# Layer-norm statistics tail moved to the Pool engine, and the softmax shift chain rebuilt as reductions with a new layout and sign

A Trainium2 kernel in raw Bass, reviewed for correctness before it was run.

## The reference

~~~python
import numpy as np
import jax
import jax.numpy as jnp
def _softmax(x, axis=-1):
    return jax.nn.softmax(x, axis=axis)
def _gelu(x):
    return jax.nn.gelu(x, approximate=True)
def _silu(x):
    return jax.nn.silu(x)
def _sigmoid(x):
    return jax.nn.sigmoid(x)
def _layernorm(x, axis=-1, eps=1e-05):
    m = jnp.mean(x, axis=axis, keepdims=True)
    v = jnp.var(x, axis=axis, keepdims=True)
    return (x - m) / jnp.sqrt(v + eps)
def _scatter_add(tgt, idx, src, axis=0):
    return tgt.at[idx].add(src)
def _segment_sum(src, seg, n):
    return jax.ops.segment_sum(src, seg, n)
kernel_name = 'mk_macaron_d1_jaxref_r8_d4f7f5'
def setup_inputs(seed: int=0):
    np.random.seed(seed)
    _w = jnp.asarray
    def _L0_attn_setup():
        import jax, jax.numpy as jnp
        import numpy as np
        import math
        N_HEADS = 16
        def _rope_cache(seq_len, head_dim, dtype):
            half = head_dim // 2
            inv_freq = 1.0 / 10000.0 ** (jnp.arange(half, dtype=jnp.float32) / half)
            t = jnp.arange(seq_len, dtype=jnp.float32)
            freqs = jnp.einsum('t,f->tf', t, inv_freq)
            cos = jnp.repeat(jnp.cos(freqs), 2, axis=-1).astype(dtype)
            sin = jnp.repeat(jnp.sin(freqs), 2, axis=-1).astype(dtype)
            return (cos, sin)
        def _rotate_half(x):
            x1 = x[..., ::2]
            x2 = x[..., 1::2]
            return jnp.stack((-x2, x1), axis=-1).reshape(x.shape)
        key = jax.random.key(seed)
        ks = jax.random.split(key, 5)
        B, T, D = (2, 256, 256)
        s = 1.0 / math.sqrt(D)
        return {'x': jax.random.normal(ks[0], (B, T, D), dtype=jnp.float32), 'Wq': jax.random.normal(ks[1], (D, D), dtype=jnp.float32) * s, 'Wk': jax.random.normal(ks[2], (D, D), dtype=jnp.float32) * s, 'Wv': jax.random.normal(ks[3], (D, D), dtype=jnp.float32) * s, 'Wo': jax.random.normal(ks[4], (D, D), dtype=jnp.float32) * s}
    _L0_attn_in = _L0_attn_setup()
    def _L0_ffn_setup():
        import jax, jax.numpy as jnp
        import numpy as np
        HIDDEN = 256
        INTER = 704
        B, S = (2, 256)
        def _ternary(key, shape):
            return jax.random.randint(key, shape, -1, 2).astype(jnp.float32)
        key = jax.random.key(seed)
        ks = jax.random.split(key, 7)
        x = jax.random.normal(ks[0], (B, S, HIDDEN), dtype=jnp.float32)
        gate_w = _ternary(ks[1], (INTER, HIDDEN))
        up_w = _ternary(ks[2], (INTER, HIDDEN))
        down_w = _ternary(ks[3], (HIDDEN, INTER))
        gate_s = jax.random.uniform(ks[4], (INTER,), minval=0.01, maxval=0.1, dtype=jnp.float32)
        up_s = jax.random.uniform(ks[5], (INTER,), minval=0.01, maxval=0.1, dtype=jnp.float32)
        down_s = jax.random.uniform(ks[6], (HIDDEN,), minval=0.01, maxval=0.1, dtype=jnp.float32)
        return {'x': x, 'gate_w': gate_w, 'up_w': up_w, 'down_w': down_w, 'gate_s': gate_s, 'up_s': up_s, 'down_s': down_s}
    _L0_ffn_in = _L0_ffn_setup()
    _d = {'L0_attn_x': _L0_attn_in['x'], 'L0_attn_Wq': _L0_attn_in['Wq'], 'L0_attn_Wk': _L0_attn_in['Wk'], 'L0_attn_Wv': _L0_attn_in['Wv'], 'L0_attn_Wo': _L0_attn_in['Wo'], 'L0_ffn_gate_w': _L0_ffn_in['gate_w'], 'L0_ffn_up_w': _L0_ffn_in['up_w'], 'L0_ffn_down_w': _L0_ffn_in['down_w'], 'L0_ffn_gate_s': _L0_ffn_in['gate_s'], 'L0_ffn_up_s': _L0_ffn_in['up_s'], 'L0_ffn_down_s': _L0_ffn_in['down_s']}
    _x0 = _d['L0_attn_x']
    _d['L0_attn_x'] = jax.random.normal(jax.random.fold_in(jax.random.key(seed), 1), (4, 1024, 256), dtype=_x0.dtype)
    del _x0
    return _d
def reference(L0_attn_x, L0_attn_Wq, L0_attn_Wk, L0_attn_Wv, L0_attn_Wo, L0_ffn_gate_w, L0_ffn_up_w, L0_ffn_down_w, L0_ffn_gate_s, L0_ffn_up_s, L0_ffn_down_s):
    def _L0_attn_ref(x, Wq, Wk, Wv, Wo):
        import jax, jax.numpy as jnp
        import numpy as np
        import math
        N_HEADS = 16
        def _rope_cache(seq_len, head_dim, dtype):
            half = head_dim // 2
            inv_freq = 1.0 / 10000.0 ** (jnp.arange(half, dtype=jnp.float32) / half)
            t = jnp.arange(seq_len, dtype=jnp.float32)
            freqs = jnp.einsum('t,f->tf', t, inv_freq)
            cos = jnp.repeat(jnp.cos(freqs), 2, axis=-1).astype(dtype)
            sin = jnp.repeat(jnp.sin(freqs), 2, axis=-1).astype(dtype)
            return (cos, sin)
        def _rotate_half(x):
            x1 = x[..., ::2]
            x2 = x[..., 1::2]
            return jnp.stack((-x2, x1), axis=-1).reshape(x.shape)
        B, T, D = x.shape
        H = N_HEADS
        hd = D // H
        def proj(W):
            return (x @ W.T).reshape(B, T, H, hd).transpose(0, 2, 1, 3)
        q, k, v = (proj(Wq), proj(Wk), proj(Wv))
        cos, sin = _rope_cache(T, hd, x.dtype)
        q = q * cos + _rotate_half(q) * sin
        k = k * cos + _rotate_half(k) * sin
        att = jnp.einsum('bhqd,bhkd->bhqk', q, k) / math.sqrt(hd)
        mask = jnp.triu(jnp.full((T, T), -jnp.inf, dtype=att.dtype), k=1)
        att = jax.nn.softmax(att + mask, axis=-1)
        out = jnp.einsum('bhqk,bhkd->bhqd', att, v)
        out = out.transpose(0, 2, 1, 3).reshape(B, T, D)
        return out @ Wo.T
    def _L0_ffn_ref(x, gate_w, up_w, down_w, gate_s, up_s, down_s):
        import jax, jax.numpy as jnp
        import numpy as np
        HIDDEN = 256
        INTER = 704
        B, S = (2, 256)
        def _ternary(key, shape):
            return jax.random.randint(key, shape, -1, 2).astype(jnp.float32)
        b, s, h = x.shape
        xf = x.reshape(b * s, h)
        g = jnp.einsum('th,ih->ti', xf, gate_w) * gate_s
        u = jnp.einsum('th,ih->ti', xf, up_w) * up_s
        hdn = jax.nn.silu(g) * u
        out = jnp.einsum('ti,hi->th', hdn, down_w) * down_s
        return out.reshape(b, s, -1)
    x = L0_attn_x
    x = x + 0.5 * _L0_ffn_ref(_layernorm(x, axis=-1), L0_ffn_gate_w, L0_ffn_up_w, L0_ffn_down_w, L0_ffn_gate_s, L0_ffn_up_s, L0_ffn_down_s)
    x = x + _L0_attn_ref(_layernorm(x, axis=-1), L0_attn_Wq, L0_attn_Wk, L0_attn_Wv, L0_attn_Wo)
    x = x + 0.5 * _L0_ffn_ref(_layernorm(x, axis=-1), L0_ffn_gate_w, L0_ffn_up_w, L0_ffn_down_w, L0_ffn_gate_s, L0_ffn_up_s, L0_ffn_down_s)
    return x
_drawn_inputs = setup_inputs
def setup_inputs(seed=0):
    import zlib
    import numpy as np
    out = dict(_drawn_inputs(seed))
    spreads = {}
    factors = {}
    for name, (base, spread) in spreads.items():
        noise = np.random.default_rng([zlib.crc32(name.encode()), seed]).standard_normal(out[name].shape)
        drawn = base * np.exp(spread * noise) if base else spread * noise
        out[name] = jnp.asarray(drawn.astype(out[name].dtype))
    for name, factor in factors.items():
        out[name] = (out[name] * factor).astype(out[name].dtype)
    return out
~~~

## The kernel before

This version passed the check below.

Parts that the change does not touch are left out, as marked.

~~~python
from contextlib import ExitStack
import numpy as np
import concourse.bass as bass
from concourse import mybir
from concourse.alu_op_type import AluOpType as ALU
F32 = mybir.dt.float32
F32R = mybir.dt.float32r
BF16 = mybir.dt.bfloat16
I32 = mybir.dt.int32
U16 = mybir.dt.uint16
ACT = mybir.ActivationFunctionType
AX = mybir.AxisListType.X
XY = mybir.AxisListType.XY
P = 128
B, T, D = 4, 1024, 256
H, HD = 16, 16
INTER = 704
NT = B * T // P
BT = T // P
NI = 6
GUW = 2 * INTER
NG = 4
GROUPS = B * NG
EPS = 1e-5
BIG = 1e30
GU_COLS = [(0, 384), (384, 768), (768, 1152), (1152, GUW)]
DN_ROWS = [(0, 3), (3, NI)]
VW = 17 * H
QK, PTN, HSLOTS = 3, 3, 8
TURN_POOL = ()
Q_PARTS, K_PARTS = (0, 0, 1), (0, 1, 0)
# ... lines 32 to 39 left out
def raises(piece):
# ... lines 41 to 43 left out
    if kind == "act_id":
        return [(kind, 16)]
    if kind in INNER:
        some = INNER[kind]
        if kind == "pool_r" and a[0] not in TURN_POOL:
            some = ()
        if kind == "dve_nm" and a[1] == 0:
            some = some[1:]
        return [(s, 1) for s in some] + [(kind, 1)]
    if kind[:4] == "dma_":
        n = 16
        if kind[:6] in DMAS:
            n *= DMAS[kind[:6]]
        return [(kind, n)]
    return [(kind, 1)]
EMPTIES = {"act_exp": "act_out", "act_o": "act_out", "act_v": "act_out", "act_xh": "act_out", "act_qk": "act_out",
           "act_silu": "act_out", "dve_max": "dve_out", "dve_rope": "dve_out", "dve_xl": "dve_out", "dve_h": "dve_out", "dve_t2": "dve_out",
           "dve_xo": "dve_out"}
INNER = {"dve_va": ("dve_bn", "dve_ag"), "dve_nm": ("dve_mn", "dve_nh", "dve_nl"), "pool_r": ("pool_ts", "pool_tc"), "dve_flagint": ("dve_flagsum",)}
DMAS = {"dma_ld": 4, "dma_zw": 3, "dma_nm": 2, "dma_oc": 2, "dma_on": 2, "dma_sp": 2, "dma_w2": 2}
def s_units(gr):
    out = []
    for c2 in range(2):
        for t in range(4 * c2, 4 * c2 + 4):
            for ch in range(c2 + 1):
                for u in ("a",) if ch == c2 and t % 4 < 2 else (0, 1):
                    out.append((gr, t, ch, u))
    return out
def s_width(t, ch):
    return 512 if ch < t // 4 else (t % 4 + 1) * P
def units_of(c2, j):
    return ("a",) if j - 4 * c2 > 1 else (0, 1)
# ... lines 76 to 79 left out
LAG = {"PE": 200, "ACT": 190, "DVE": 150, "POOL": 120, "SP": 1900}
ENGINES = {"pe": "PE", "act": "ACT", "dve": "DVE", "pool": "POOL", "dma": "SP"}
# ... lines 82 to 236 left out
MODE_PLACE, WAIT_NS, DMA_RATE, WINDOW = 1.14, 80, 200.0, 56.5
MODE_NS = {("full", "half"): 170, ("col", "half"): 105, ("half", "full"): 175, ("half", "col"): 117, ("full", "col"): 70, ("col", "full"): 70,
           ("half", "mask"): 23, ("mask", "half"): 82, ("full", "mask"): 186, ("col", "mask"): 126, ("mask", "full"): 214, ("mask", "col"): 145,
           ("mask", "mask"): 103}
RELOAD_NS = 90
MODE_COST = {("full", "half"): 1, ("col", "half"): 1, ("half", "full"): 1, ("half", "col"): 1, ("full", "col"): 1, ("col", "full"): 1}
AHEAD = 4.3
WARM_SPAN, WARM_SHARE, WARM_COLD = 2700.0, 0.59, 10000.0
BUSY = {"full": 0.92, "half": 0.85, "mask": 0.75, "col": 0.95}
FILL = {"full": "full", "half": "half", "mask": "half", "col": "half"}
ARRAY = {"full": "full", "half": "half", "mask": "half", "col": "col"}
URGE = {"pe_s": (12, 12, 12, 12, 4, 0, 0), "pe_st": (12, 12, 8, 8, 0, 0, 0)}
QUOTA = {"pe_s": 5, "pe_st": 5}
def x_ready(who, c):
    if who == "f1":
        return [("dma_x00",), ("dma_x02",)] if c == 0 else [(f"dma_x{c}",)]
# ... lines 253 to 263 left out
PT_USES = 10
# ... lines 265 to 270 left out
def timetable():
    p = Timetable()
    add = p.add
    F = 16.4
    f1 = [12 + F * c + (8 if c else 0) for c in range(9)]
    G = 27.5
    at0 = f1[8] + 4
    A = [at0 + G * gr for gr in range(GROUPS + 2)]
# ... lines 279 to 287 left out
                for m in range(6):
                    add(-100 + n, 600, f"dma_wc{m}", after=[(f"dma_rg{m}" if m < 4 else f"dma_rd{m - 4}",)], size=0.24e6)
                    n += 1
        add(-101, 100, "act_id")
    def x_pass(who, c, at):
        p.ring(*(("XA", 1) if (who, c // 2) == ("a", 0) else ("X", 2)), (who, c))
        p.ring("ST", 2, (who, c))
        p.ring("XN", 1, (who, c))
        st, xn, x = p.prior["ST", (who, c)], p.prior["XN", (who, c)], p.prior["XA" if (who, c // 2) == ("a", 0) else "X", (who, c)]
        add(at, 1900, "dve_va", who, c, after=x_ready(who, c) + ([("act_xn",) + st] if st else []))
        add(at, 1070, "pool_rs", who, c, after=[("dve_va", who, c)])
        add(at, 110, "dve_nb", who, c, after=[("pool_rs", who, c)])
        add(at + 2, 4 * 491, "act_xn", who, c, after=[("dve_nb", who, c)] + ([("pe_xT",) + xn + (1,)] if xn else []))
        for kt in range(2):
            add(at + 4, 400, "pe_xT", who, c, kt, after=[("act_xn", who, c), ("act_id",)] + (x_users(*x) if x else []), room=(1,))
            add(at + 5, act_ns(512), "act_xh", who, c, kt, after=[("pe_xT", who, c, kt)] + (x_users(*x) if x else []))
            add(at + 5, dve_ns(512), "dve_xl", who, c, kt, after=[("act_xh", who, c, kt)], empties=[("pe_xT", who, c, kt)])
    def x_in(who, c):
        return [(s, who, c, kt) for kt in range(2) for s in ("act_xh", "dve_xl")]
    def weights():
        for m, n in enumerate((0, 1, 2, 3, 4, 5)):
            cols = 768 if n != 3 else 512
            add(-50 + m, dve_ns(cols), "dve_flag", n, after=[(f"dma_rg{n}" if n < 4 else f"dma_rd{n - 4}",)])
        add(-20, 100, "dve_flags", after=[("dve_flag", n) for n in range(6)])
        add(-20, 100, "pe_flag", after=[("dve_flags",), ("pool_const",)], room=(1,))
        add(-20, 400, "dve_flagint", after=[("pe_flag",)], empties=[("pe_flag",)])
        add(-20, 1000, "pe_branch", after=[("dve_flagint",)])
        for n, cols in (("q", 1536), ("o", 512)):
            add(f1[1] - 2, act_ns(cols), "act_wh", n, after=[("dma_r" + n,)])
# ... lines 317 to 522 left out
def macaron(nc, x_in, wgu, wd, wqkv, wo, gsc, usc, dsc, ident_in, cos_in, sin_in, mask_in, out):
    ctx = ExitStack()
    with ctx:
# ... lines 526 to 540 left out
        psum = ctx.enter_context(nc.psum_tensor("psum", [P, 8, 512], F32))
        X = place("X", [P, NT, D])
        IDT = place("IDT", [P, P])
        COS = place("COS", [P, T])
        SIN = place("SIN", [P, T])
        DS = place("DS", [P, D])
        GS = place("GS", [P, NI])
        US = place("US", [P, NI])
        EB = place("EB", [P, 2, P], BF16)
        MB = place("MB", [P, P + 64], BF16)
        CST = place("CST", [P, 8])
        NH, ONE, FS = CST[:, 0:4], CST[:, 4:5], CST[0:1, 5:6]
        FL = place("FL", [P, 16])
        FLAG = place("FLAG", [1, 2], I32)
        ST, MV = ([place(f"{n}{i}", [P, 4, s]) for i in range(2)] for n, s in (("ST", 6), ("MV", 2)))
        ROW = place("ROW", [P, 2, 3, 4])
        VE, RS, NB = ([ROW[:, i, n, :] for i in range(2)] for n in range(3))
        NP = [place(f"NP{i}", [P, 2, BT, 4]) for i in range(2)]
        NM = [place(f"NM{i}", [P, 2, 2, 2, 2, 4], F32R) for i in range(2)]
        NMT = [place(f"NMT{i}", [P, 32]) for i in range(2)]
        SU, RC = ([place(f"{n}{i}", [P, 16]) for i in range(2)] for n in ("SU", "RC"))
        ONES = place("ONES", [2, 32], F32R)
        WOH = place("WOH", [P, 2, D], F32R)
        WOL = place("WOL", [P, 2, D], F32R)
        XN = place("XN", [P, 4, D])
        XH = [place(f"XH{i}", [P, 2, 512], F32R) for i in range(2)]
        XL = [place(f"XL{i}", [P, 2, 512], F32R) for i in range(2)]
        w2 = cursor[0]
        WQH = place("WQH", [P, 2, 768], F32R)
        WQL = place("WQL", [P, 2, 768], F32R)
        raw = cursor[0]
        TR = place("TR", [P, 4, 512])
        ZH = place("ZH", [P, 2, 512], F32R)
        ZL = place("ZL", [P, 2, 512], F32R)
        V0 = place("V0", [P, BT * VW + 16])
        qk0 = cursor[0]
        Q = [place("Q0", [P, 2, T], F32R)]
        K = [place("K0", [P, 2, T], F32R)]
# ... lines 579 to 586 left out
        V = [V0, V1]
# ... lines 588 to 590 left out
        OP, _ = lay(oc_at, *((f"{n}{i}", [P, 512], F32R) for i in range(4) for n in ("OL", "OH")))
# ... lines 592 to 610 left out
        ZD = nc.dram_tensor("zd", (B, 2, 3, 2, 8, H, T), F32, kind="Internal").ap()
        NMD = nc.dram_tensor("nmd", (2, 32, P), F32, kind="Internal").ap()
        OD = nc.dram_tensor("od", (2, P, 512), F32, kind="Internal").ap()
        RD_ = nc.dram_tensor("rd_", (2, 4, 512), F32, kind="Internal").ap()
        WGD = nc.dram_tensor("wgd", (P, 2, GUW), F32, kind="Internal").ap()
        WDD = nc.dram_tensor("wdd", (P, NI, D), F32, kind="Internal").ap()
# ... lines 617 to 625 left out
        for name in ("PE", "ACT", "DVE", "POOL", "SP"):
            for piece in plan.order[name]:
                for signal, by in raises(piece):
                    sem = EMPTIES.get(signal, signal)
                    if sem not in sems:
                        sems[sem] = ctx.enter_context(nc.semaphore(sem))
# ... lines 632 to 634 left out
        S = sems | {signal: sems[sem] for signal, sem in EMPTIES.items() if sem in sems}
        def bank(*use):
            return psum[:, plan.bank[use][0], :]
        def pair(*use):
            return bank(*use).rearrange("p (a n) -> p a n", a=2)
        def x_ring(who, c):
# ... lines 641 to 675 left out
                e.wait_ge("dma_w2")
            else:
                e.wait_ge(f"dma_wc{gu_part(col)}")
        def h_lanes(i):
            return (slice(0, P), slice(0, P)) if i < NI - 1 else (slice(0, 64), slice(64, P))
        def pt_view(gr, c2, j):
            s, off = pt_slot_of(c2, j)
            w = 512 - e_skip(c2, j)
            return PT[(PT_USES * gr + s) % PTN][:, 4 * off:4 * off + 4 * w].rearrange("p (h n) -> p h n", h=4)
        def shift_parts(gr, c2, part):
            return NM[gr % 2][:, c2, :, part, :, :].rearrange("p a b t -> p t a b")
        def tensor_program(e, todo, general):
            tn = nc.tensor
            def take(piece):
                for was in sorted(emptied.get(piece, ()), key=lambda was: -done[was]):
                    e.wait_ge(*was)
            def three(dst, terms, last):
                for m, (x, w) in enumerate(terms):
                    ins = tn.matmul(dst, x, w, start=(m == 0), stop=(m == len(terms) - 1))
                ins.then_inc(S[last], 1)
            for piece in todo:
                kind, a = piece[0], piece[1:]
                if kind == "pe_warm":
                    e.wait_ge("act_id")
                    take(piece)
                    r = slice(0, P if plan.mode[piece] == "full" else 64)
                    tn.matmul(bank(*piece)[:, 0:P], IDT[r, :], IDT[r, :], start=True, stop=True)
                elif kind == "pe_xT":
                    who, c, kt = a
                    e.wait_ge("act_id")
                    e.wait_ge("act_xn", who, c)
                    take(piece)
                    for i in range(4):
                        ins = tn.transpose(bank(*piece)[:, i * P:(i + 1) * P], XN[:, i, kt * P:(kt + 1) * P], IDT[:, :])
                    ins.then_inc(S["pe_xT"], 1)
                elif kind in ("pe_g", "pe_u"):
                    ph, c, i = a
# ... lines 713 to 717 left out
                    for kt in range(2):
                        wait_x_in(e, who, c, kt)
                        w = WG[ph][:, kt, col:col + P]
                        for m, part in enumerate((XH, XL)):
                            x = part[k][:, kt, :]
                            ins = tn.matmul(bank(*piece), f32(w) if general else w, f32(x) if general else x,
                                            start=(kt + m == 0), stop=(kt + m == 2))
                    ins.then_inc(S[kind], 1)
                elif kind == "pe_flag":
                    e.wait_ge("dve_flags")
                    e.wait_ge("pool_const")
                    take(piece)
                    tn.matmul(bank(*piece)[0:1, 0:6], ONE, FL[:, 8:14], start=True, stop=True).then_inc(S["pe_flag"], 1)
                elif kind == "pe_dn":
                    ph, c, pr, tt = a
# ... lines 733 to 746 left out
                    for n, (part, i) in enumerate(terms):
                        h, w = part[:, rows], WD[ph][:, i, :]
                        ins = tn.matmul(dst, f32(h) if general else h, f32(w) if general else w, start=(n == 0), stop=(n == len(terms) - 1))
                    ins.then_inc(S["pe_dn"], 1)
                elif kind == "pe_qk":
                    b, cc, w, ab = a
# ... lines 753 to 772 left out
                elif kind == "pe_s":
                    gr, t, ch, u = a
                    k, c2 = gr % QK, t // 4
                    n, diag = s_width(t, ch), ch == c2
                    e.wait_ge(*ld(gr, ch))
                    e.wait_ge(*ld(gr, c2))
                    e.wait_ge("act_mk")
# ... lines 780 to 786 left out
                    for half in range(2 if diag else 0):
                        for hh in range(2):
# ... lines 789 to 795 left out
                            ins = tn.matmul(dst, EB[r, half, :], m, start=False, stop=(half == 1))
                    ins.then_inc(S["pe_s"], 1)
                elif kind == "pe_st":
                    gr, c2, j, u = a
# ... lines 800 to 806 left out
                    for p in ((0, 1) if u == "a" else (u,)):
                        for hh in range(2):
                            r = slice(64 * hh, 64 * hh + 50)
                            dst = pair(*piece, hh)[:, p, :] if u == "a" else bank(*piece, hh)[:, base:512]
                            ins = tn.matmul(dst, K[k][r, p, j * P:(j + 1) * P], Q[k][r, p, 512 * c2 + base:512 * c2 + 512], start=True, stop=True)
                    ins.then_inc(S["pe_st"], 1)
                elif kind == "pe_pv":
                    gr, c2, jj = a
# ... lines 815 to 817 left out
                    for j in (2 * jj, 2 * jj + 1):
# ... lines 819 to 825 left out
                        for h in (3, 2, 1, 0):
                            col = VW * j + 17 * (4 * g + h)
                            ins = tn.matmul(bank(*piece)[32 * h:32 * h + 32, skip:512], V[b % 2][:, col:col + 32], pt_view(gr, c2, j)[:, h, :],
                                            start=(j == 0), stop=(j == 4 * c2 + 3))
                    ins.then_inc(S["pe_pv"], 1)
                elif kind == "pe_o":
                    b, t = a
# ... lines 833 to 844 left out
        def scalar_program(e):
            sc = nc.scalar
            for piece in plan.order["ACT"]:
# ... lines 848 to 850 left out
                elif kind == "act_wh":
                    n = a[0]
                    e.wait_ge(f"dma_r{n}")
                    src, dst = (RQ, WQH) if n == "q" else (RO, WOH)
                    sc.activation(dst[:, :, :], src[:, :, :], ACT.Copy).then_inc(S["act_wh"], 1)
                elif kind == "act_mk":
                    e.wait_ge("dma_mk")
                    sc.activation(EB[:, :, :], MK[:, 0:256].rearrange("p (a n) -> p a n", a=2), ACT.Copy)
                    sc.activation(MB[:, :], MK[:, 256:448], ACT.Copy).then_inc(S["act_mk"], 1)
                elif kind == "act_xn":
                    who, c = a
                    k = slot["ST", (who, c)]
                    was = prior["XN", (who, c)]
                    e.wait_ge("dve_nb", who, c)
                    if was:
                        e.wait_ge("pe_xT", *was, 1)
                    for i in range(4):
                        ins = sc.activation(XN[:, i, :], X[:, tile_of(who, c, i), :], ACT.Identity,
                                            bias=NB[k][:, i:i + 1], scale=RS[k][:, i:i + 1])
                    ins.then_inc(S["act_xn"], 1)
                elif kind == "act_xh":
                    who, c, kt = a
                    e.wait_ge("pe_xT", *a)
                    wait_x_rows(e, who, c)
                    sc.activation(XH[x_slot(who, c)][:, kt, :], bank("pe_xT", *a), ACT.Copy).then_inc(S["act_xh"], 1)
                elif kind == "act_silu":
                    ph, c, i = a
# ... lines 878 to 884 left out
                    elif ph == 2:
                        e.wait_ge("pe_st", GROUPS - 1, 1, 7, "a")
                    sc.activation(G[ph][slot[f"Gf{ph}", a]][ul, :], bank(*gate)[gl, :], ACT.Silu, scale=GS[gl, i:i + 1]).then_inc(S["act_silu"], 1)
                elif kind == "act_hh":
                    ph, c, i = a
# ... lines 890 to 894 left out
                    elif ph == 2:
                        e.wait_ge("pe_st", GROUPS - 2, 1, 7, "a")
                    sc.activation(HH[ph][slot[f"hf{ph}", a]][ul, :], HF[ph][slot[f"Gf{ph}", a]][ul, :], ACT.Copy).then_inc(S["act_hh"], 1)
                elif kind == "act_zh":
                    b, cc, w = a
                    was = prior["T", a]
                    e.wait_ge("pool_r", *a)
                    if was:
                        e.wait_ge("dma_zw", *was)
# ... lines 904 to 919 left out
                elif kind == "act_exp":
# ... lines 921 to 930 left out
                    else:
                        src, dst = bank("pe_st", *a)[:, skip:512], pt_view(gr, c2, j)[:, 2 * hh + u, :]
                    sc.activation(dst, src, ACT.Exp, scale=0.25).then_inc(S["act_exp"], 1)
                elif kind == "act_o":
                    gr, c2 = a
# ... lines 936 to 946 left out
        def vector_program(e):
            ve = nc.vector
            for piece in plan.order["DVE"]:
                kind, a = piece[0], piece[1:]
                if kind == "dve_va":
                    who, c = a
                    k = slot["ST", a]
                    was = prior["ST", a]
                    for ready in x_ready(who, c):
                        e.wait_ge(*ready)
                    if was:
                        e.wait_ge("act_xn", *was)
                    for i in range(4):
                        ins = ve.bn_stats(ST[k][:, i, :], X[:, tile_of(who, c, i), :])
                    ins.then_inc(S["dve_bn"], 1)
                    e.wait_ge("dve_bn", *a)
                    for i in range(4):
                        ins = ve.bn_aggr(MV[k][:, i, :], ST[k][:, i, :])
                    ins.then_inc(S["dve_ag"], 1)
                    e.wait_ge("dve_ag", *a)
                    ve.tensor_scalar(VE[k], MV[k][:, :, 1], EPS, None, ALU.add).then_inc(S["dve_va"], 1)
                elif kind == "dve_nb":
                    who, c = a
                    k = slot["ST", a]
                    e.wait_ge("pool_rs", *a)
                    ve.scalar_tensor_tensor(NB[k], MV[k][:, :, 0], -1.0, RS[k], ALU.mult, ALU.mult).then_inc(S["dve_nb"], 1)
                elif kind == "dve_xl":
                    who, c, kt = a
                    e.wait_ge("act_xh", *a)
                    k = x_slot(who, c)
                    ve.tensor_tensor(XL[k][:, kt, :], bank("pe_xT", *a), f32(XH[k][:, kt, :]), ALU.subtract).then_inc(S["dve_xl"], 1)
                elif kind == "dve_flag":
                    n = a[0]
                    e.wait_ge(f"dma_rg{n}" if n < 4 else f"dma_rd{n - 4}")
                    words = RG[:, :, slice(*GU_COLS[n])] if n < 4 else RD[:, slice(*DN_ROWS[n - 4]), :]
                    low = words.bitcast(U16).rearrange("p a (n s) -> p a n s", s=2)[:, :, :, 0]
                    ve.tensor_reduce(out=FL[:, n:n + 1], in_=low, axis=XY, op=ALU.max).then_inc(S["dve_flag"], 1)
                elif kind == "dve_flags":
                    for n in range(6):
                        e.wait_ge("dve_flag", n)
                    ve.tensor_scalar(FL[:, 8:14], FL[:, 0:6], 0.0, None, ALU.not_equal).then_inc(S["dve_flags"], 1)
                elif kind == "dve_flagint":
                    e.wait_ge("pe_flag")
                    ve.tensor_reduce(out=FS, in_=bank("pe_flag")[0:1, 0:6], axis=AX, op=ALU.add).then_inc(S["dve_flagsum"], 1)
                    e.wait_ge("dve_flagsum")
                    ve.tensor_copy(FLAG[0:1, 0:1], FS).then_inc(S["dve_flagint"], 1)
                elif kind == "dve_h":
                    ph, c, i = a
# ... lines 995 to 1002 left out
                    ve.scalar_tensor_tensor(HF[ph][k][ul, :], bank("pe_u", *a)[ul, :], US[ul, i:i + 1], G[ph][k][ul, :],
                                            ALU.mult, ALU.mult).then_inc(S["dve_h"], 1)
                elif kind == "dve_hl":
                    ph, c, i = a
                    _, ul = h_lanes(i)
                    s = slot[f"hf{ph}", a]
                    e.wait_ge("act_hh", *a)
                    ve.tensor_tensor(HH[ph][s][0:64, :], HF[ph][slot[f"Gf{ph}", a]][ul, :], f32(HH[ph][s][ul, :]), ALU.subtract).then_inc(S["dve_hl"], 1)
                elif kind == "dve_t2":
                    ph, c, pr = a
# ... lines 1013 to 1020 left out
                    ve.scalar_tensor_tensor(T2[ph][slot["T2" + who, a]][:, :].rearrange("p (a n) -> p a n", a=2),
                                            bank("pe_dn", ph, c, pr, 0).rearrange("p (a n) -> p a n", a=2), 0.5,
                                            DS[:, :].unsqueeze(1).broadcast_to([P, 2, D]), ALU.mult, ALU.mult).then_inc(S["dve_t2"], 1)
                elif kind == "dve_rope":
                    b, cc, w = a
# ... lines 1026 to 1033 left out
                        wait_weights(e)
                    for ab in range(2):
                        e.wait_ge("pe_qk", *a, ab)
                        ps = bank("pe_qk", *a, ab)
                        ve.tensor_tensor(TR[:, ab, :], ps, COS[:, n], ALU.mult)
                        ins = ve.tensor_tensor(TR[:, 3 - ab, :], ps, SIN[:, n], ALU.mult)
                    ins.then_inc(S["dve_rope"], 1)
                elif kind == "dve_max":
                    gr, t, ch, u, hh = a
                    n, sel = s_width(t, ch), 0 if ch == t // 4 else 1
                    e.wait_ge("pe_s", gr, t, ch, u)
                    if gr >= 2:
                        e.wait_ge("dve_nm", gr - 2, 1)
                    acc = NP[gr % 2][:, sel, t, :]
                    if u == "a":
                        acc, src = acc[:, 2 * hh:2 * hh + 2], pair("pe_s", *a)[:, :, 0:n]
                    else:
                        acc, src = acc[:, 2 * hh + u:2 * hh + u + 1], bank("pe_s", *a)[:, 0:n]
                    ve.tensor_reduce(out=acc, in_=src, axis=AX, op=ALU.max, negate=True).then_inc(S["dve_max"], 1)
                elif kind == "dve_nm":
                    gr, c2 = a
                    t = slice(4 * c2, 4 * c2 + 4)
                    np_ = NP[gr % 2]
                    for unit in s_units(gr):
                        for hh in range(2 if unit[1] // 4 == c2 else 0):
                            e.wait_ge("dve_max", *unit, hh)
                    if c2:
                        ve.tensor_tensor(np_[:, 0, t, :], np_[:, 0, t, :], np_[:, 1, t, :], ALU.min).then_inc(S["dve_mn"], 1)
                        e.wait_ge("dve_mn", *a)
                    src = np_[:, 0, t, :].rearrange("p t (a b) -> p t a b", a=2)
                    ve.tensor_copy(shift_parts(gr, c2, 0), src).then_inc(S["dve_nh"], 1)
                    e.wait_ge("dve_nh", *a)
                    ve.tensor_tensor(shift_parts(gr, c2, 1), src, f32(shift_parts(gr, c2, 0)), ALU.subtract).then_inc(S["dve_nl"], 1)
                    e.wait_ge("dve_nl", *a)
                    if gr:
                        e.wait_ge(*turn_of("nw", gr - 1, c2))
                    both = f32(NM[gr % 2][:, c2, :, :, :, :]).rearrange("p a b c t -> p (a b c t)")
                    ve.transpose(NMT[c2][:, :], both).then_inc(S["dve_nm"], 1)
                elif kind == "dve_rc":
                    gr, c2 = a
                    e.wait_ge(*turn_of("rs", gr, c2))
                    if gr:
                        e.wait_ge(*turn_of("rw", gr - 1, c2))
                    ve.reciprocal(RC[c2][:, :], SU[c2][:, :]).then_inc(S["dve_rc"], 1)
                elif kind == "dve_xo":
                    b, pr = a
                    tt = BT * b + 2 * pr
                    e.wait_ge("pe_o", b, 2 * pr + 1)
                    ve.tensor_tensor(X[:, tt:tt + 2, :], bank("pe_o", b, 2 * pr).rearrange("p (a n) -> p a n", a=2), X[:, tt:tt + 2, :],
                                     ALU.add).then_inc(S["dve_xo"], 1)
        def gpsimd_program(e):
            gp_ = nc.gpsimd
            for piece in plan.order["POOL"]:
                kind, a = piece[0], piece[1:]
                if kind == "pool_const":
                    gp_.memset(NH, -0.5)
                    gp_.memset(f32(ONES[:, :]), 1.0)
                    gp_.memset(ONE, 1.0).then_inc(S["pool_const"], 1)
                elif kind == "pool_rs":
                    who, c = a
                    k = slot["ST", a]
                    e.wait_ge("dve_va", *a)
                    e.wait_ge("pool_const")
                    gp_.tensor_tensor(RS[k], VE[k], NH, ALU.pow).then_inc(S["pool_rs"], 1)
                elif kind == "pool_wl":
                    n = a[0]
                    e.wait_ge("act_wh", n)
                    src, hi, lo = (RQ, WQH, WQL) if n == "q" else (RO, WOH, WOL)
                    gp_.tensor_tensor(lo[:, :, :], src[:, :, :], f32(hi[:, :, :]), ALU.subtract).then_inc(S["pool_wl"], 1)
                elif kind == "pool_hl":
                    ph, c, i = a
                    s = slot[f"hf{ph}", a]
                    e.wait_ge("act_hh", *a)
                    gp_.tensor_tensor(HL[ph][s][:, :], HF[ph][slot[f"Gf{ph}", a]][:, :], f32(HH[ph][s][:, :]), ALU.subtract).then_inc(S["pool_hl"], 1)
                elif kind == "pool_x":
                    ph, c, pr = a
                    t = 4 * c + 2 * pr
                    e.wait_ge("dve_t2", *a)
                    e.wait_ge("act_xn", f"f{ph}", c)
                    gp_.tensor_tensor(X[:, t:t + 2, :], X[:, t:t + 2, :], T2[ph][slot[f"T2f{ph}", a]][:, :].rearrange("p (a n) -> p a n", a=2),
                                      ALU.add).then_inc(S["pool_x"], 1)
                elif kind == "pool_v1":
                    i = a[0]
                    if i:
                        wait_ffn1(e)
                    gp_.memset(V[i][:, :], 1.0).then_inc(S["pool_v1"], 1)
                elif kind == "pool_r":
                    b, cc, w = a
                    n = slice(512 * cc, 512 * cc + 512)
                    if b in TURN_POOL:
# ... lines 1124 to 1127 left out
                        gp_.tensor_tensor(TR[:, 2, :], TR[:, 1, :], SIN[:, n], ALU.mult)
                        gp_.tensor_tensor(TR[:, 3, :], TR[:, 0, :], SIN[:, n], ALU.mult).then_inc(S["pool_ts"], 1)
                        e.wait_ge("pool_ts", *a)
                        gp_.tensor_tensor(TR[:, 0, :], TR[:, 0, :], COS[:, n], ALU.mult)
                        gp_.tensor_tensor(TR[:, 1, :], TR[:, 1, :], COS[:, n], ALU.mult).then_inc(S["pool_tc"], 1)
                        e.wait_ge("pool_tc", *a)
                    else:
                        e.wait_ge("dve_rope", *a)
                    gp_.tensor_tensor(TR[:, 0, :], TR[:, 0, :], TR[:, 2, :], ALU.subtract)
                    gp_.tensor_tensor(TR[:, 1, :], TR[:, 1, :], TR[:, 3, :], ALU.add).then_inc(S["pool_r"], 1)
                elif kind == "pool_zl":
                    was = prior["T", a]
                    e.wait_ge("act_zh", *a)
                    if was:
                        e.wait_ge("dma_zw", *was)
                    gp_.tensor_tensor(ZL[:, :, :], TR[:, 0:2, :], f32(ZH[:, :, :]), ALU.subtract).then_inc(S["pool_zl"], 1)
                elif kind == "pool_mask":
                    gr, c2, j = a
# ... lines 1146 to 1151 left out
                elif kind == "pool_on":
# ... lines 1153 to 1155 left out
                    n = 2 * (2 * gp + c2)
                    gp_.tensor_tensor(OC[n][:, :], OC[n][:, :], OC[n + 1][:, :], ALU.mult).then_inc(S["pool_on"], 1)
                elif kind == "pool_ll":
                    b, gp, c2 = a
                    e.wait_ge("act_lh", *a)
                    n = 2 * (2 * gp + c2)
                    gp_.tensor_tensor(OP[n][:, :], OC[n][:, :], f32(OP[n + 1][:, :]), ALU.subtract).then_inc(S["pool_ll"], 1)
        def sync_program(e):
            sy = nc.sync
            for piece in plan.order["SP"]:
# ... lines 1166 to 1180 left out
                elif name == "ds":
                    sy.dma_start(DS[:, :], dsc.unsqueeze(0).broadcast_to([P, D])).then_inc(sem, 16)
                elif name in ("gs", "us"):
                    dst, src = (GS, gsc) if name == "gs" else (US, usc)
                    sy.dma_start(dst[:, :], src).then_inc(sem, 16)
                elif name in ("cos", "sin"):
                    dst, src = (COS, cos_in) if name == "cos" else (SIN, sin_in)
                    sy.dma_start(dst[:, :], src).then_inc(sem, 16)
                elif name == "mk":
                    sy.dma_start(MK[:, :], mask_in).then_inc(sem, 16)
# ... lines 1191 to 1214 left out
                elif name[:2] == "on":
                    k = int(name[2])
                    wait_qk_buffer(e, k)
                    e.wait_ge("pool_const")
                    src = f32(ONES[:, :]).unsqueeze(1).broadcast_to([2, 64, 32])
                    for hh in range(2):
                        dst = f32(K[k][64 * hh + 48:64 * hh + 50, :, :]).rearrange("r p (a n) -> r (p a) n", n=32)
                        sy.dma_start(dst, src).then_inc(sem, 16)
                elif name == "zw":
                    b, cc, w = a
                    e.wait_ge("act_zh", *a)
                    e.wait_ge("pool_zl", *a)
                    for s in range(3):
                        src = (ZH, ZL)[(Q_PARTS, K_PARTS)[w][s]]
                        dst = ZD[b, w, s].rearrange("a d h n -> (d h) a n")[:, :, 512 * cc:512 * cc + 512]
                        sy.dma_start(dst, f32(src[:, :, :])).then_inc(sem, 16)
                elif name[:2] == "ld":
                    gr, cc = a
# ... lines 1233 to 1236 left out
                    for w, dst in enumerate((Q, K)):
                        src = ZD[b, w].rearrange("s a d h n -> (s a d) h n")
                        for hh in range(2):
                            h0 = 4 * g + 2 * hh
                            sy.dma_start(f32(dst[gr % QK][64 * hh:64 * hh + 48, :, 512 * cc:512 * cc + 512]),
                                         src[:, h0:h0 + 2, 512 * cc:512 * cc + 512]).then_inc(sem, 16)
                elif name[:2] == "nw":
                    gr, c2 = a
                    e.wait_ge("dve_nm", *a)
                    if gr:
                        e.wait_ge(*turn_of("nm", gr - 1, c2))
                    sy.dma_start(NMD[c2].rearrange("r (k n) -> k r n", k=4), NMT[c2][:, :]).then_inc(sem, 16)
                elif name[:2] == "nm":
                    gr, c2 = a
                    e.wait_ge(*turn_of("nw", gr, c2))
                    wait_qk_buffer(e, gr)
                    for hh in range(2):
                        src = NMD[c2, 16 * hh:16 * hh + 16, :].rearrange("(a b t) q -> a b (t q)", a=2, b=2)
                        sy.dma_start(f32(Q[gr % QK][64 * hh + 48:64 * hh + 50, :, 512 * c2:512 * c2 + 512]), src).then_inc(sem, 16)
                elif name[:2] == "ow":
                    gr, c2 = a
                    e.wait_ge("act_o", *a)
                    if gr:
                        e.wait_ge(*turn_of("oc", gr - 1, c2))
                    sy.dma_start(OD[c2], OS[c2][:, :]).then_inc(sem, 16)
                elif name[:2] == "rs":
                    gr, c2 = a
                    e.wait_ge(*turn_of("ow", gr, c2))
                    if gr:
                        e.wait_ge("dve_rc", gr - 1, c2)
                    src = OD[c2].rearrange("(h r) q -> h r q", h=4)[:, HD, :].rearrange("h (a n) -> h a n", n=16)
                    sy.dma_start(SU[c2][:, :], src).then_inc(sem, 16)
                elif name[:2] == "rw":
                    gr, c2 = a
# ... lines 1271 to 1274 left out
                elif name[:2] == "oc":
# ... lines 1276 to 1285 left out
                    r = slice(64 * (g % 2), 64 * (g % 2) + 64)
                    sy.dma_start(oc[r, :], src[:, 0:HD, :]).then_inc(sem, 16)
                    sy.dma_start(sc_[r, :], RD_[c2].unsqueeze(1).broadcast_to([4, HD, 512])).then_inc(sem, 16)
                elif name == "out":
                    c, pr = a
# ... lines 1291 to 1312 left out
        def _(eng):
# ... lines 1314 to 1316 left out
            tensor_program(pe, todo[:cut], True)
            pe.wait_ge("dve_flagint")
            flag = nc.tensor.alloc_register("general")
            nc.tensor.reg_load(flag, FLAG[0:1, 0:1])
# ... lines 1321 to 1332 left out
def kernel(**inputs):
# ... lines 1334 to 1375 left out
    args = [nc.dram_tensor(n, v.shape, mybir.dt.from_np(v.dtype), kind="ExternalInput").ap() for n, v in arrays.items()]
    out = nc.dram_tensor("out", (B, T, D), F32, kind="ExternalOutput").ap()
# ... lines 1378 to 1381 left out
~~~

## The change

The change takes small two-port and two-input instructions off the Vector engine. After `bn_aggr`, Pool now adds epsilon, raises to -0.5 and forms the negated mean times the reciprocal deviation, so `dve_nb` disappears. The running maxima are written directly in the order the transpose needs. The shift is split into high and low parts by two `tensor_reduce` calls, with the high part stored positive and its row of `ONES` set to -1.

~~~diff
--- before.py
+++ after.py
@@ -58,9 +58,9 @@
     return [(kind, 1)]
 EMPTIES = {"act_exp": "act_out", "act_o": "act_out", "act_v": "act_out", "act_xh": "act_out", "act_qk": "act_out",
            "act_silu": "act_out", "dve_max": "dve_out", "dve_rope": "dve_out", "dve_xl": "dve_out", "dve_h": "dve_out", "dve_t2": "dve_out",
            "dve_xo": "dve_out"}
-INNER = {"dve_va": ("dve_bn", "dve_ag"), "dve_nm": ("dve_mn", "dve_nh", "dve_nl"), "pool_r": ("pool_ts", "pool_tc"), "dve_flagint": ("dve_flagsum",)}
+INNER = {"pool_const": ("pool_ones",), "dve_va": ("dve_bn",), "pool_rs": ("pool_va", "pool_pw"), "dve_nm": ("dve_mn", "dve_nh", "dve_nl"), "pool_r": ("pool_ts", "pool_tc"), "dve_flagint": ("dve_flagsum",)}
 DMAS = {"dma_ld": 4, "dma_zw": 3, "dma_nm": 2, "dma_oc": 2, "dma_on": 2, "dma_sp": 2, "dma_w2": 2}
 def s_units(gr):
     out = []
     for c2 in range(2):
@@ -293,12 +293,11 @@
         p.ring(*(("XA", 1) if (who, c // 2) == ("a", 0) else ("X", 2)), (who, c))
         p.ring("ST", 2, (who, c))
         p.ring("XN", 1, (who, c))
         st, xn, x = p.prior["ST", (who, c)], p.prior["XN", (who, c)], p.prior["XA" if (who, c // 2) == ("a", 0) else "X", (who, c)]
-        add(at, 1900, "dve_va", who, c, after=x_ready(who, c) + ([("act_xn",) + st] if st else []))
-        add(at, 1070, "pool_rs", who, c, after=[("dve_va", who, c)])
-        add(at, 110, "dve_nb", who, c, after=[("pool_rs", who, c)])
-        add(at + 2, 4 * 491, "act_xn", who, c, after=[("dve_nb", who, c)] + ([("pe_xT",) + xn + (1,)] if xn else []))
+        add(at, 1750, "dve_va", who, c, after=x_ready(who, c) + ([("act_xn",) + st] if st else []))
+        add(at, 1400, "pool_rs", who, c, after=[("dve_va", who, c)])
+        add(at + 2, 4 * 491, "act_xn", who, c, after=[("pool_rs", who, c)] + ([("pe_xT",) + xn + (1,)] if xn else []))
         for kt in range(2):
             add(at + 4, 400, "pe_xT", who, c, kt, after=[("act_xn", who, c), ("act_id",)] + (x_users(*x) if x else []), room=(1,))
             add(at + 5, act_ns(512), "act_xh", who, c, kt, after=[("pe_xT", who, c, kt)] + (x_users(*x) if x else []))
             add(at + 5, dve_ns(512), "dve_xl", who, c, kt, after=[("act_xh", who, c, kt)], empties=[("pe_xT", who, c, kt)])
@@ -554,10 +553,10 @@
         FLAG = place("FLAG", [1, 2], I32)
         ST, MV = ([place(f"{n}{i}", [P, 4, s]) for i in range(2)] for n, s in (("ST", 6), ("MV", 2)))
         ROW = place("ROW", [P, 2, 3, 4])
         VE, RS, NB = ([ROW[:, i, n, :] for i in range(2)] for n in range(3))
-        NP = [place(f"NP{i}", [P, 2, BT, 4]) for i in range(2)]
-        NM = [place(f"NM{i}", [P, 2, 2, 2, 2, 4], F32R) for i in range(2)]
+        NP = [place(f"NP{i}", [P, 2, 16]) for i in range(2)]
+        SH = [place(f"SH{i}", [P, 2, 3, 16], F32R) for i in range(2)]
         NMT = [place(f"NMT{i}", [P, 32]) for i in range(2)]
         SU, RC = ([place(f"{n}{i}", [P, 16]) for i in range(2)] for n in ("SU", "RC"))
         ONES = place("ONES", [2, 32], F32R)
         WOH = place("WOH", [P, 2, D], F32R)
@@ -681,10 +680,12 @@
         def pt_view(gr, c2, j):
             s, off = pt_slot_of(c2, j)
             w = 512 - e_skip(c2, j)
             return PT[(PT_USES * gr + s) % PTN][:, 4 * off:4 * off + 4 * w].rearrange("p (h n) -> p h n", h=4)
-        def shift_parts(gr, c2, part):
-            return NM[gr % 2][:, c2, :, part, :, :].rearrange("p a b t -> p t a b")
+        def maxima_of(gr, t, ch):
+            if t < 4:
+                return f32(SH[gr % 2][:, 0, 0, :]).rearrange("p (a b t) -> p a b t", a=2, b=2)[:, :, :, t]
+            return NP[gr % 2][:, ch, :].rearrange("p (a b t) -> p a b t", a=2, b=2)[:, :, :, t - 4]
         def tensor_program(e, todo, general):
             tn = nc.tensor
             def take(piece):
                 for was in sorted(emptied.get(piece, ()), key=lambda was: -done[was]):
@@ -860,9 +861,9 @@
                 elif kind == "act_xn":
                     who, c = a
                     k = slot["ST", (who, c)]
                     was = prior["XN", (who, c)]
-                    e.wait_ge("dve_nb", who, c)
+                    e.wait_ge("pool_rs", who, c)
                     if was:
                         e.wait_ge("pe_xT", *was, 1)
                     for i in range(4):
                         ins = sc.activation(XN[:, i, :], X[:, tile_of(who, c, i), :], ACT.Identity,
@@ -961,16 +962,9 @@
                     ins.then_inc(S["dve_bn"], 1)
                     e.wait_ge("dve_bn", *a)
                     for i in range(4):
                         ins = ve.bn_aggr(MV[k][:, i, :], ST[k][:, i, :])
-                    ins.then_inc(S["dve_ag"], 1)
-                    e.wait_ge("dve_ag", *a)
-                    ve.tensor_scalar(VE[k], MV[k][:, :, 1], EPS, None, ALU.add).then_inc(S["dve_va"], 1)
-                elif kind == "dve_nb":
-                    who, c = a
-                    k = slot["ST", a]
-                    e.wait_ge("pool_rs", *a)
-                    ve.scalar_tensor_tensor(NB[k], MV[k][:, :, 0], -1.0, RS[k], ALU.mult, ALU.mult).then_inc(S["dve_nb"], 1)
+                    ins.then_inc(S["dve_va"], 1)
                 elif kind == "dve_xl":
                     who, c, kt = a
                     e.wait_ge("act_xh", *a)
                     k = x_slot(who, c)
@@ -1039,37 +1033,34 @@
                         ins = ve.tensor_tensor(TR[:, 3 - ab, :], ps, SIN[:, n], ALU.mult)
                     ins.then_inc(S["dve_rope"], 1)
                 elif kind == "dve_max":
                     gr, t, ch, u, hh = a
-                    n, sel = s_width(t, ch), 0 if ch == t // 4 else 1
+                    n = s_width(t, ch)
                     e.wait_ge("pe_s", gr, t, ch, u)
                     if gr >= 2:
                         e.wait_ge("dve_nm", gr - 2, 1)
-                    acc = NP[gr % 2][:, sel, t, :]
+                    acc = maxima_of(gr, t, ch)[:, hh, :]
                     if u == "a":
-                        acc, src = acc[:, 2 * hh:2 * hh + 2], pair("pe_s", *a)[:, :, 0:n]
+                        src = pair("pe_s", *a)[:, :, 0:n]
                     else:
-                        acc, src = acc[:, 2 * hh + u:2 * hh + u + 1], bank("pe_s", *a)[:, 0:n]
+                        acc, src = acc[:, u:u + 1], bank("pe_s", *a)[:, 0:n]
                     ve.tensor_reduce(out=acc, in_=src, axis=AX, op=ALU.max, negate=True).then_inc(S["dve_max"], 1)
                 elif kind == "dve_nm":
                     gr, c2 = a
-                    t = slice(4 * c2, 4 * c2 + 4)
-                    np_ = NP[gr % 2]
+                    sh = SH[gr % 2][:, c2, :, :]
                     for unit in s_units(gr):
                         for hh in range(2 if unit[1] // 4 == c2 else 0):
                             e.wait_ge("dve_max", *unit, hh)
                     if c2:
-                        ve.tensor_tensor(np_[:, 0, t, :], np_[:, 0, t, :], np_[:, 1, t, :], ALU.min).then_inc(S["dve_mn"], 1)
+                        ve.tensor_reduce(out=f32(sh[:, 0, :]), in_=NP[gr % 2][:, :, :].rearrange("p s n -> p n s"), axis=AX, op=ALU.min).then_inc(S["dve_mn"], 1)
                         e.wait_ge("dve_mn", *a)
-                    src = np_[:, 0, t, :].rearrange("p t (a b) -> p t a b", a=2)
-                    ve.tensor_copy(shift_parts(gr, c2, 0), src).then_inc(S["dve_nh"], 1)
+                    ve.tensor_reduce(out=sh[:, 1, :], in_=f32(sh[:, 0, :]).unsqueeze(2), axis=AX, op=ALU.max, negate=True).then_inc(S["dve_nh"], 1)
                     e.wait_ge("dve_nh", *a)
-                    ve.tensor_tensor(shift_parts(gr, c2, 1), src, f32(shift_parts(gr, c2, 0)), ALU.subtract).then_inc(S["dve_nl"], 1)
+                    ve.tensor_reduce(out=f32(sh[:, 2, :]), in_=f32(sh[:, 0:2, :]).rearrange("p s n -> p n s"), axis=AX, op=ALU.add).then_inc(S["dve_nl"], 1)
                     e.wait_ge("dve_nl", *a)
                     if gr:
                         e.wait_ge(*turn_of("nw", gr - 1, c2))
-                    both = f32(NM[gr % 2][:, c2, :, :, :, :]).rearrange("p a b c t -> p (a b c t)")
-                    ve.transpose(NMT[c2][:, :], both).then_inc(S["dve_nm"], 1)
+                    ve.transpose(NMT[c2][:, :], f32(sh[:, 1:3, :]).rearrange("p s n -> p (s n)")).then_inc(S["dve_nm"], 1)
                 elif kind == "dve_rc":
                     gr, c2 = a
                     e.wait_ge(*turn_of("rs", gr, c2))
                     if gr:
@@ -1086,16 +1077,23 @@
             for piece in plan.order["POOL"]:
                 kind, a = piece[0], piece[1:]
                 if kind == "pool_const":
                     gp_.memset(NH, -0.5)
-                    gp_.memset(f32(ONES[:, :]), 1.0)
+                    gp_.memset(f32(ONES[:, :]), 1.0).then_inc(S["pool_ones"], 1)
+                    e.wait_ge("pool_ones")
+                    gp_.memset(f32(ONES[0:1, :]), -1.0)
                     gp_.memset(ONE, 1.0).then_inc(S["pool_const"], 1)
                 elif kind == "pool_rs":
                     who, c = a
                     k = slot["ST", a]
                     e.wait_ge("dve_va", *a)
                     e.wait_ge("pool_const")
-                    gp_.tensor_tensor(RS[k], VE[k], NH, ALU.pow).then_inc(S["pool_rs"], 1)
+                    gp_.tensor_scalar(VE[k], MV[k][:, :, 1], EPS, None, ALU.add).then_inc(S["pool_va"], 1)
+                    e.wait_ge("pool_va", *a)
+                    gp_.tensor_scalar(NB[k], MV[k][:, :, 0], -1.0, None, ALU.mult)
+                    gp_.tensor_tensor(RS[k], VE[k], NH, ALU.pow).then_inc(S["pool_pw"], 1)
+                    e.wait_ge("pool_pw", *a)
+                    gp_.tensor_tensor(NB[k], NB[k], RS[k], ALU.mult).then_inc(S["pool_rs"], 1)
                 elif kind == "pool_wl":
                     n = a[0]
                     e.wait_ge("act_wh", n)
                     src, hi, lo = (RQ, WQH, WQL) if n == "q" else (RO, WOH, WOL)
@@ -1250,9 +1248,9 @@
                     gr, c2 = a
                     e.wait_ge(*turn_of("nw", gr, c2))
                     wait_qk_buffer(e, gr)
                     for hh in range(2):
-                        src = NMD[c2, 16 * hh:16 * hh + 16, :].rearrange("(a b t) q -> a b (t q)", a=2, b=2)
+                        src = NMD[c2].rearrange("(s a b t) q -> a s b (t q)", s=2, a=2, b=2)[hh]
                         sy.dma_start(f32(Q[gr % QK][64 * hh + 48:64 * hh + 50, :, 512 * c2:512 * c2 + 512]), src).then_inc(sem, 16)
                 elif name[:2] == "ow":
                     gr, c2 = a
                     e.wait_ge("act_o", *a)
~~~

## The check

The check is the build for the chip, then a run in the instruction-level simulator with its race detector on. The run must end, and the outputs must be finite and agree with the reference within bounds. The ways it can end:

A. it passes
B. a data race: two accesses to the same memory (SBUF, PSUM or DRAM) that nothing orders, a PSUM bank conflict among them
C. a semaphore race: a wait that different increments can meet, or an increment or clear that is not ordered with a wait and can change what the wait sees
D. deadlock or hang: instructions wait on each other for ever, whether the build finds the cycle, the simulator stops, or the run times out
E. NaN or inf turns up in an output or on the way
F. wrong values: finite, but they differ from the reference by more than the check allows
G. a read of memory that was never written or still holds another tile's data, or an access out of bounds
H. the build refuses the kernel: no space, an operand or instruction that the hardware rules do not allow, or a check of the builder such as low-precision accumulation
I. the chip stops the program with an error

## The review, before the run

**Layer-norm chain.**
- `dve_va` now ends on the last `bn_aggr`. Pool waits for it before reading `MV[k]`.
- `VE[k]` is read by the power only after `e.wait_ge("pool_va", *a)`.
- The first write of `NB[k]` carries no increment, but the `RS` power issued after it does. The final product waits on `pool_pw`. `pool_const` already relied on this: `NH` is written two memsets before the signalled one and read by Pool afterwards.
- `act_xn` waits on `pool_rs`, raised by Pool's last instruction, so both `RS` and `NB` are covered.

**Reuse of MV, VE, RS and NB.** The ring has two slots. The next `dve_va` on a slot waits `act_xn` of the previous user. That piece waited `pool_rs`, which follows every Pool read of `MV`. Pool's later writes to `NB` and `RS` follow the new `dve_va`, so ACT's old reads are ordered too.

**Semaphore counts.**
- `INNER` lists `pool_ones`, `pool_va` and `pool_pw`, each raised once per piece. `dve_ag` is gone from both the table and the code.
- The special case in `raises` tests `kind == "pool_r"`, so it does not catch `pool_rs`.
- `dve_mn` is still raised only for `c2 == 1`, matching `some[1:]`.
- The net cost is one extra semaphore.

**Order in the plan.** `pool_rs` follows `dve_va`, and `act_xn` follows `pool_rs`. The new inner waits are on Pool's own earlier instructions. No cycle appears.

**Maxima.**
- For `t < 4` only `ch = 0` exists, and the result goes straight to `SH[:, 0, 0, :]`, 16 values.
- For `t >= 4`, `NP[:, ch, :]` gets 2 × 16 values. `s_units` covers both pairs, either as "a" or as 0 and 1, and `hh` covers the halves. Every element is written before it is read.
- `dve_max` waits `dve_nm(gr-2, 1)`, later on DVE than `dve_nm(gr-2, 0)`. That protects both `SH` and `NP`.

**Shift algebra.**
- Part 0 is -max, part 1 is h = round(max), and part 2 is -max + h.
- K row 48 is -1 and row 49 is +1, so the product adds -h + (-max + h) = -max.
- The low part is no longer rounded on write, but it is an exact short residual.
- Any leftover error is constant per query and cancels against the softmax denominator.

**Layout.**
- The transposed row index is 16s + 8a + 4b + t, with a = `hh`.
- The load uses `"(s a b t) q -> a s b (t q)"` and `[hh]`, giving [2, 2, 512] at offset 1024·hh. This matches two Q partitions, two pairs and 512 columns.
- `t` and `q` still merge, with strides 128 and 1. The DMA count stays 2.

**ONES.** The second memset overlaps the first and waits `pool_ones`. It starts at partition 0. The `on` DMAs wait `pool_const`, which is raised after it. Row 0 of the source lands on K row 48 in each half.

**Space.** The old `NP` and `NM` took 2·256 + 2·256 bytes per partition. The new `NP` and `SH` take 2·128 + 2·384. Both total 1024, so later addresses do not move.

**Numerics.** `NB` = (-mean)·rs and `RS` = (var + eps)^-0.5 are the same formulas. The Trainium skill's GPSIMD Engine Reference says its ordinary elementwise path computes in fp32.

**Least trusted place.** This is `ve.tensor_reduce(out=sh[:, 1, :], in_=f32(sh[:, 0, :]).unsqueeze(2), ...)`, which reduces an axis of length 1 into a float32r output. The builder could object to the dtype, or a size-1 dimension could be dropped. The operator is `max`, not an accumulation, and the element is four bytes. The `add` reduction writes through an `f32` view. The shapes [P, 16, 1] and [P, 16] are consistent. A smaller risk is a leftover use of `NM` or `dve_nb` in omitted lines.

Chances: A 0.81, B 0.04, C 0.01, D 0.03, E 0.01, F 0.03, G 0.01, H 0.05, I 0.01.

Forecast: A

## The result

The version passed the check. It also gave the right result on a Trainium2 chip.

## Which parts matter

Each of these was run through the same check:

- the change without its part at lines 1090 to 1254 (from `gp_.memset(f32(ONES[:, :]), 1.0)`) of the kernel before: read memory that it had not written, or went out of bounds ("RuntimeError: Attempt to read data for sbuf tensor ROW_65 (id: 22) accessed memory that's uninitialized")

## Why

The change moves two duties, the epsilon add and the `NB` product, from DVE to Pool, and gives the shift a new layout and sign. Each move holds because writer and reader were changed together.

**Statistics on Pool.** `dve_va` now ends with `bn_aggr` and `ins.then_inc(S["dve_va"], 1)`, so nothing on DVE writes `VE` any more. Pool fills it with `gp_.tensor_scalar(VE[k], MV[k][:, :, 1], EPS, None, ALU.add).then_inc(S["pool_va"], 1)` and waits `pool_va` before the power.

The run with a part left out decides this point. Without the Pool part, the simulator reported a read of uninitialised memory in `ROW_65`. `VE`, `RS` and `NB` are all views of `ROW`. With the old Pool code and the new DVE code, the first read in that chain is the power reading `VE`, which nobody had written. The message names only `ROW`, so that it was `VE` is an inference.

**`NB` in two steps.** The first `NB` write carries no increment. Pool issues it before the power, and the product waits `pool_pw`, the power's completion. Every instruction here covers the same partitions, so of the data that Pool wrote, each Q7 core reads only what it wrote itself. The Trainium skill's GPSIMD Engine Reference puts the hazard between consecutive Pool instructions where a different core wrote the partitions. ACT waits `pool_rs`, raised by the last product, so `RS` and `NB` are both ready. Raising `pool_rs` on the power instead would have let ACT read a half-made `NB` (not run).

**Reuse of a slot.** The next `dve_va` on a slot waits `e.wait_ge("act_xn", *was)`. ACT's `act_xn` had itself waited `pool_rs`, so Pool's reads of `MV` and ACT's reads of `RS` and `NB` are over.

**Maxima.** For `t < 4`, `maxima_of` points into `SH[:, 0, 0, :]`. For `t >= 4` it points into `NP[:, ch, :]`, and the `ALU.min` reduction over both `ch` rows fills `SH[:, 1, 0, :]`. `s_units` visits every `t`, `ch` and pair, so all 16 columns are written. The wait on `dve_nm` of `gr - 2` protects the next use.

**Sign and layout.** Part 1 is h, the rounded maximum, and part 2 is -max + h. Transposed rows are numbered 16s + 8a + 4b + t, and `"(s a b t) q -> a s b (t q)"` with `[hh]` puts h on Q row 48 and the remainder on row 49. `ONES[0:1, :]` is -1 and feeds K row 48, so the product adds -h + (-max + h) = -max. The overlapping memset waits `pool_ones`, and the `on` DMAs wait `pool_const`, raised later.

**Not settled.** The shift is one number per query, and V's column of ones puts the same exponentials in the denominator. A wrong sign in `ONES` would shift by about +max, and a swapped s and a would shift by another per-query number. Both could cancel in the output unless the exponential overflowed or underflowed. Neither was run, so passing values alone do not prove the shift; the index and sign arithmetic is what speaks for it. The part left out bundles Pool, `ONES` and the `nm` source, and its run stopped at `ROW` before it tested the last two. The plan's piece order and any leftover uses of `NM` lie in lines not printed; the build and the clean run are what speak for them.

## On a chip

A simulator pass leaves open whether consecutive Pool instructions and the float32r rounding behave the same on silicon; the GPSIMD page warns of the first where one core reads another's partitions, and for the second nothing is shown. Here the version was also run on a Trainium2 chip and gave the right result, though no timing is shown.

## The review in hindsight

The forecast was right. The deciding step was following each moved buffer to its new writer and its last reader: "`VE[k]` is read by the power only after `e.wait_ge("pool_va", *a)`", then `act_xn` on `pool_rs`, raised by Pool's last instruction. The run without the Pool part fits this: it stopped on an unwritten read in `ROW`. No other part was left out in a run.

The place named least trusted, the length-1 `tensor_reduce` into a float32r output, was accepted by the build and did no harm.

One claim was thinner than it looked. That "it is an exact short residual" was stated without the rounding width, which the printed code does not give. The next line, that an error constant per query cancels, carried the point. The review did not take that line further: the same cancellation could hide a wrong sign or a wrong row, so a pass says less about the shift than its algebra does.

## What to carry to other kernels

When a computation moves to another engine, list every buffer the old engine wrote and find its new writer and the semaphore its reader now waits on; a writer dropped on one side can show up in the simulator as a read of uninitialised memory, if nothing else wrote the buffer. Check that the final signal sits on the instruction that finishes the last output, not on an intermediate one, and that the other outputs are ordered before it. When a layout and a sign change together, do the index and sign arithmetic by hand from writer to reader.
